# A change to a kernel

A Trainium2 kernel in raw Bass. Each change is traced through the code before it is run; then its result is given, and at the end why.

## The inputs

From the reference program:

~~~python
kernel_name = 'mk_lm_tower_d1_tok_ids2048_r4_417db0'
~~~

The reference program's inputs, by name, type and shape:

~~~text
x: int32 [32, 128]
L0_tok_weight: float32 [32000, 512]
L0_tok_lora_A: float32 [16, 32000]
L0_tok_lora_B: float32 [512, 16]
L0_tok_magnitude: float32 [512]
L0_attn_w_q: float32 [512, 512]
L0_attn_w_k: float32 [512, 512]
L0_attn_w_v: float32 [512, 512]
L0_attn_w_o: float32 [512, 512]
L0_ffn_Wr: float32 [8, 512]
L0_ffn_Wg: float32 [8, 352, 512]
L0_ffn_Wu: float32 [8, 352, 512]
L0_ffn_Wd: float32 [8, 512, 352]
L0_ffn_Wsg: float32 [704, 512]
L0_ffn_Wsu: float32 [704, 512]
L0_ffn_Wsd: float32 [512, 704]
~~~

## The kernel

This version passes the check below. Parts that the changes do not touch are left out, as marked.

~~~python
from contextlib import ExitStack
import concourse.bass as bass
from concourse import mybir
F32 = mybir.dt.float32
F32R = mybir.dt.float32r
BF16 = mybir.dt.bfloat16
I32 = mybir.dt.int32
U32 = mybir.dt.uint32
ALU = mybir.AluOpType
ACT = mybir.ActivationFunctionType
X_AXIS = mybir.AxisListType.X
P = 128
SEQS, T = 32, 128
D = 512
KT = D // P
HEADS, DH = 16, 32
GROUPS = P // DH
PER_GROUP = HEADS // GROUPS
VOCAB, RANK = 32000, 16
LORA_SCALE = 2.0
EXPERTS, TOP = 8, 2
LN_EPS = 1e-5
QUANT_MIN = 1e-5
QMAX = 127.0
ROUNDER = 1.5 * 2.0**23
CHUNK = 1000
CHUNKS = VOCAB // CHUNK
HALF = CHUNK // 2
SEQ_GROUP = 4
assert CHUNKS == SEQS
def after(eng, semaphore, value):
    if not isinstance(value, int) or value > 0:
        eng.wait_ge(semaphore, value)
def row(tile, i):
    return tile[:, bass.ds(i, 1), :].rearrange("p a d -> p (a d)")
def embed(nc, ids, table, table_t, lora_a, lora_a_t, lora_b_t, magnitude_t, attn_ws, H, wT, w_scale, S_bc, ident, ones):
    with ExitStack() as ctx:
        def sb(name, shape, dt=F32):
            return ctx.enter_context(nc.sbuf_tensor(name, shape, dt))
        def ps(name, shape):
            return ctx.enter_context(nc.psum_tensor(name, shape, F32))
        def sem(name):
            return ctx.enter_context(nc.semaphore(name))
# ... lines 44 to 46 left out
        rows_i = sb("rows_i", [P, SEQS], I32)
        a_rows = sb("a_rows", [P, SEQS, DH])
        a_group = sb("a_group", [P, P])
        a_group_t = sb("a_group_t", [P, P])
        b_rep = sb("b_rep", [P, D])
# ... lines 52 to 58 stand in the diff
        root = sb("root", [P, KT])
        half = sb("half", [P, KT])
        mag = sb("mag", [P, KT])
        col_scale = sb("col_scale", [P, KT])
# ... lines 63 to 68 stand in the diff
        misc_ps = ps("misc_ps", [P, 512])
# ... lines 70 to 76 stand in the diff
        b_hi, b_lo, a_hi, a_lo = sem("b_hi"), sem("b_lo"), sem("a_hi"), sem("a_lo")
        normed, added, squared, part_added, lora_free = sem("normed"), sem("added"), sem("squared"), sem("part_added"), sem("lora_free")
        grouped, group_turned, group_copied, lora_done = sem("grouped"), sem("group_turned"), sem("group_copied"), sem("lora_done")
        w_abs, w_tot, w_scaled, w_step = sem("w_abs"), sem("w_tot"), sem("w_scaled"), sem("w_step")
        rooted, scaled, diagonal, spread, norm_out = sem("rooted"), sem("scaled"), sem("diagonal"), sem("spread"), sem("norm_out")
        block = ctx.enter_context(nc.Block())
        trips = CHUNKS // 4
        w_f = [H[:, SEQS - (4 - n) * KT:SEQS - (3 - n) * KT, :] for n in range(4)]
        table_t_v = table_t.rearrange("(k p) v -> p k v", p=P)
        @block.sync
        def _(sp):
            sp.dma_start(ids_i[:, :], ids).then_inc(ids_in, 16)
            sp.wait_ge(operands_zeroed, 3)
            for r in range(3):
                sp.dma_start(b_f[32 * r:32 * r + RANK, :], lora_b_t).then_inc(b_in, 16)
            for j in range(GROUPS):
                sp.dma_start(b_rep[DH * j:DH * j + RANK, :], lora_b_t).then_inc(b_in, 16)
            sp.dma_start(mag[:, :], magnitude_t).then_inc(b_in, 16)
            sp.sem_inc(squared, 4 * KT)
            sp.sem_inc(a_lo, 4)
            with sp.Fori(0, trips) as g:
                for q in range(4):
                    c = g * 4 + q
                    sp.wait_ge(a_lo, c + 1)
                    for r in range(2):
                        sp.dma_start(a_f[32 * r:32 * r + RANK, q, :], lora_a[:, bass.ds(c * CHUNK, CHUNK)]).then_inc(a_in[q], 16)
                    sp.wait_ge(squared, (c + 1) * KT)
                    sp.dma_start(W[:, q, :, :], table_t_v[:, :, bass.ds(c * CHUNK, CHUNK)]).then_inc(w_in[q], 16)
        @block.gpsimd
        def _(pool):
            pool.memset(ident[:, :], 0.0).then_inc(id_zero, 1)
# ... lines 108 to 127 stand in the diff
        def _(act):
            for n in range(4):
                act.dma_start(w_f[n], attn_ws[n].rearrange("(k p) c -> p k c", p=P)).then_inc(attn_in, 16)
            act.sem_inc(added, 2)
            act.wait_ge(attn_in, 16 * 4)
            for n in range(4):
                act.activation(wT[n][:, :, :], w_f[n], ACT.Abs, accum_out=w_sum[:, n:n + 1]).then_inc(w_abs, 1)
            act.wait_ge(b_in, 16 * 8)
# ... lines 136 to 143 stand in the diff
                        act.wait_ge(part_added, c + 1)
                    act.wait_ge(added, c * KT + k + 3)
                    act.activation(W[:, q, k, :], W[:, q, k, :], ACT.Square, accum_out=part[:, q % 2, k:k + 1]).then_inc(squared, 1)
# ... lines 147 to 166 stand in the diff
            dve.memset(b_rep[:, :], 0.0).then_inc(operands_zeroed, 1)
            dve.memset(a_f[:, :, :], 0.0).then_inc(operands_zeroed, 1)
            dve.memset(total[:, :], 0.0).then_inc(const_ready, 1)
            dve.sem_inc(part_added, 2)
# ... lines 171 to 173 left out
            dve.tensor_scalar(wrap[:, :], ids_f[:, :], 0.0, float(VOCAB), ALU.is_lt, ALU.mult).then_inc(ids_step, 1)
            dve.wait_ge(ids_step, 2)
            dve.tensor_tensor(ids_f[:, :], ids_f[:, :], wrap[:, :], ALU.add).then_inc(ids_step, 1)
            dve.wait_ge(ids_step, 3)
            dve.tensor_scalar(ids_f[:, :], ids_f[:, :], 0.0, float(VOCAB - 1), ALU.max, ALU.min).then_inc(ids_step, 1)
            dve.wait_ge(ids_step, 4)
            dve.tensor_copy(rows_i[:, :], ids_f[:, :]).then_inc(ids_step, 1)
# ... lines 181 to 241 stand in the diff
            for k in range(KT):
                dve.tensor_scalar(diag[:, k, :], ident[:, :], col_scale[:, k:k + 1], None, ALU.mult).then_inc(diagonal, 1)
            dve.wait_ge(spread, 1)
            dve.tensor_copy(S_bc[:, :], misc_ps[:, :]).then_inc(norm_out, 1)
            dve.wait_ge(norm_out, 1)
        @block.tensor
# ... lines 248 to 254 stand in the diff
                for k in range(KT):
# ... lines 256 to 262 stand in the diff
                pe.transpose(turn_ps[:, 0:P], a_group[:, :], ident[:, :]).then_inc(group_turned, 1)
            def lora_rows(i, j, g):
                pe.wait_ge(group_copied, g + 1)
# ... lines 266 to 283 stand in the diff
                               skip_group_check=True)
            mm.then_inc(spread, 1)
class Live:
    def __init__(self, step, odd, back):
        self.i = step - back
        self.b = (odd + back) % 2
        self.yes = not isinstance(self.i, int) or 0 <= self.i < SEQS
        self.next = self.i + 1
def attend(nc, router_t, x2_dram, H, wT, w_scale, S_bc, ident, ones, gate_values, gate_experts):
    with ExitStack() as ctx:
        def sb(name, shape, dt=F32):
            return ctx.enter_context(nc.sbuf_tensor(name, shape, dt))
        def pair(name, shape, dt=F32):
            return [sb(f"{name}{i}", shape, dt) for i in range(2)]
        def ps(name, shape, dt=F32):
            return ctx.enter_context(nc.psum_tensor(name, shape, dt))
        def sem(name):
            return ctx.enter_context(nc.semaphore(name))
# ... lines 302 to 308 stand in the diff
        carried = sb("carried", [P, 6])
        carried_b = sb("carried_b", [P, 1])
        stats = sb("stats", [P, 6])
        moments = pair("moments", [P, 2])
        rstd = pair("rstd", [P, 2])
        y = pair("y", [P, D])
# ... lines 315 to 318 left out
        z = pair("z", [P, D])
        xq = pair("xq", [P, D], BF16)
        xqT = pair("xqT", [P, KT, T], BF16)
        diag = pair("diag_t", [P, P])
        scale_bc = sb("scale_bc", [P, T])
        QT = pair("QT", [P, KT, T])
        K_T = sb("K_T", [P, KT, T])
        KTx = pair("KTx", [P, KT, GROUPS, T])
        VX = pair("VX", [P, HEADS, DH + 1])
        rowmax = sb("rowmax", [P, HEADS])
        negmax = sb("negmax", [P, P], F32R)
# ... lines 330 to 333 left out
        attn = sb("attn", [P, D])
# ... lines 335 to 338 left out
        z2 = sb("z2", [P, D])
        aq = sb("aq", [P, D], BF16)
        aqT = sb("aqT", [P, KT, T], BF16)
# ... lines 342 to 344 left out
        x2 = pair("x2", [P, D])
        x2T = sb("x2T", [P, KT, T])
        neg_logit = sb("neg_logit", [P, 1])
        e_logit = sb("e_logit", [P, EXPERTS])
        e_sum = sb("e_sum", [P, 1])
        e_inv = sb("e_inv", [P, 1])
        gate = sb("gate", [P, EXPERTS])
        top_v = sb("top_v", [P, 8])
# ... lines 353 to 359 stand in the diff
                 " inv_done attn_done absmax2_done dequant2_done quant2_done o_scaled z2_done aq_done aq_turned aqT_done projected residual_done"
                 " stats2_done moments2_done eps2_added rstd2_done x2_done x2_turned x2T_done logits_done neg_logit_done e_done e_inv_done"
                 " gate_done top_v_done top_i_done gates_kept").split()
        s = {n: sem(n) for n in names}
        x2_out = [sem(f"x2_out{i}") for i in range(2)]
# ... lines 365 to 373 left out
        PROBS_BANK = (1, 0, 2, 1)
        def steps(eng, body):
            def run(k, odd):
                body(Live(k, odd, -2), Live(k, odd, -1), Live(k, odd, 0), Live(k, odd, 1), Live(k, odd, 2), Live(k, odd, 3))
            for k in range(FIRST, LOOP_FROM):
                run(k, k % 2)
            with eng.Fori(0, (LOOP_TO - LOOP_FROM) // 2) as pair_of_steps:
# ... lines 381 to 385 left out
        def _(sp):
            sp.dma_start(wr[:, :, :], router_t.rearrange("(k p) e -> p k e", p=P)).then_inc(w_in, 16)
            def body(norm, fit, proj, score, out, route):
                if route.yes:
                    sp.wait_ge(x2_done, route.next)
                    sp.dma_start(x2_dram[bass.ds(route.i * T, T), :], x2[route.b][:, :]).then_inc(x2_out[route.b], 16)
            steps(sp, body)
            for b in range(2):
# ... lines 394 to 413 stand in the diff
                    pool.wait_ge(rows_scaled, norm.next)
                if fit.yes:
                    pool.wait_ge(dequant_done, fit.next)
                    after(pool, spread_done, fit.i - 1)
                    pool.tensor_tensor(diag[fit.b][:, :], ident[:, :], dequant[fit.b][:, 0:1].to_broadcast([P, P]), ALU.mult).then_inc(diag_done, 1)
                    pool.wait_ge(diag_done, fit.next)
                if proj.yes:
                    pool.wait_ge(K_scaled, proj.next)
                    after(pool, scores_done, (proj.i - 1) * GROUPS)
                    for n, j in enumerate((1, 3)):
                        at = slice(DH * j, DH * (j + 1))
                        pool.tensor_tensor(KTx[proj.b][at, :, j, :], K_T[at, :, :], ones[at, :].unsqueeze(1).to_broadcast([DH, KT, T]),
                                           ALU.mult).then_inc(KTx_odd, 1)
                        pool.wait_ge(KTx_odd, proj.i * 2 + n + 1)
                if norm.yes:
                    pool.wait_ge(moments_done, norm.next)
                    after(pool, y_done, norm.i)
                    pool.tensor_tensor(rstd[norm.b][:, 0:1], moments[norm.b][:, 1:2], eps[:, :], ALU.add).then_inc(eps_added, 1)
                    pool.wait_ge(eps_added, norm.next)
                    pool.tensor_tensor(rstd[norm.b][:, 1:2], rstd[norm.b][:, 0:1], minus_half[:, :], ALU.pow).then_inc(rstd_done, 1)
# ... lines 434 to 443 left out
        def _(act):
            def body(norm, fit, proj, score, out, route):
# ... lines 446 to 453 left out
                if proj.yes:
# ... lines 455 to 457 left out
                    act.activation(VX[proj.b][:, :, 0:DH], bank[3][:, :].rearrange("p (h d) -> p h d", h=HEADS), ACT.Copy,
                                   scale=v_scale[proj.b][:, 0:1]).then_inc(V_done, 1)
# ... lines 460 to 463 left out
                if proj.yes:
                    act.wait_ge(K_scaled, proj.next)
                    after(act, scores_done, (proj.i - 1) * GROUPS)
                    for j in (0, 2):
                        at = slice(DH * j, DH * (j + 1))
# ... lines 469 to 473 left out
                if score.yes:
# ... lines 475 to 477 left out
                    for n in range(2):
                        act.wait_ge(shifted, score.i * GROUPS + 2 * n + 2)
                        after(act, prob_turned, score.i * GROUPS)
                        act.activation(prob[:, 2 * n:2 * n + 2, :], S[:, 2 * n:2 * n + 2, :], ACT.Exp).then_inc(exp_done, 1)
                if route.yes:
                    act.wait_ge(neg_logit_done, route.next)
                    after(act, gate_done, route.i)
                    act.activation(e_logit[:, :], bank[3][:, 0:EXPERTS], ACT.Exp, bias=neg_logit[:, 0:1], accum_out=e_sum[:, 0:1]).then_inc(e_done, 1)
                if score.yes:
                    for j in range(GROUPS):
                        act.wait_ge(prob_turned, score.i * GROUPS + j + 1)
                        after(act, heads_done, score.i * GROUPS)
                        act.activation(probT[:, j, :], bank[PROBS_BANK[j]][:, :], ACT.Copy).then_inc(probT_done, 1)
                if fit.yes:
                    act.wait_ge(xq_turned, fit.next)
                    after(act, v_done, fit.i - 1)
                    act.activation(xqT[fit.b][:, :, :], bank[0].bitcast(BF16)[:, 0:D].rearrange("p (k t) -> p k t", k=KT), ACT.Copy).then_inc(xqT_done, 1)
                    act.wait_ge(spread_done, fit.next)
                    after(act, K_scaled, fit.i)
                    act.activation(scale_bc[:, :], bank[3][:, 0:T], ACT.Copy).then_inc(scale_bc_done, 1)
# ... lines 498 to 507 stand in the diff
                dve.wait_ge(semaphore, value)
                dve.tensor_copy(carried[:, c:c + 1], carried_b[:, :])
            def body(norm, fit, proj, score, out, route):
                def row_maxima(j):
                    dve.wait_ge(scores_done, score.i * GROUPS + j + 1)
                    dve.tensor_reduce(rowmax[:, j * PER_GROUP:(j + 1) * PER_GROUP], S[:, j, :].rearrange("p (m t) -> p m t", m=PER_GROUP),
                                      X_AXIS, ALU.max).then_inc(max_done, 1)
                if out.yes:
                    dve.wait_ge(heads_done, out.next * GROUPS)
                    dve.reciprocal(inv_sum[:, :, :], S[:, :, 0:PER_GROUP * (DH + 1)].rearrange("p j (m d) -> p j m d", m=PER_GROUP)[:, :, :, DH]).then_inc(inv_done, 1)
                    dve.wait_ge(inv_done, out.next)
                    after(dve, z2_done, out.i)
                    heads = attn[:, :].rearrange("p (j m d) -> p j m d", j=GROUPS, m=PER_GROUP)
                    found = S[:, :, 0:PER_GROUP * (DH + 1)].rearrange("p j (m d) -> p j m d", m=PER_GROUP)[:, :, :, 0:DH]
                    dve.tensor_tensor(heads, found, inv_sum[:, :, :].unsqueeze(3).to_broadcast([P, GROUPS, PER_GROUP, DH]), ALU.mult).then_inc(attn_done, 1)
                bc = scale_bc[:, :].unsqueeze(1).to_broadcast([P, KT, T])
# ... lines 524 to 597 left out
                if out.yes:
                    dve.wait_ge(rstd2_done, out.next)
                    after(dve, x2_out[out.b], (out.i // 2) * 16 if isinstance(out.i, int) else (out.i - out.b) * 8)
                    dve.tensor_scalar(x2[out.b][:, :], row(H, out.i), moments2[:, 0:1], rstd2[:, 1:2], ALU.subtract, ALU.mult).then_inc(x2_done, 1)
                if route.yes:
# ... lines 603 to 605 left out
                    dve.tensor_scalar(gate[:, :], e_logit[:, :], e_inv[:, 0:1], None, ALU.mult).then_inc(gate_done, 1)
# ... lines 607 to 610 left out
                    dve.tensor_scalar(row(gate_values, route.i), top_v[:, 0:TOP], 1.0, None, ALU.mult).then_inc(gates_kept, 1)
                    dve.wait_ge(top_i_done, route.next)
                    dve.tensor_scalar(row(gate_experts, route.i), top_i[:, 0:TOP], 1.0, None, ALU.mult).then_inc(gates_kept, 1)
            steps(dve, body)
# ... lines 615 to 621 stand in the diff
                for k in range(KT):
                    mm = pe.transpose(to[:, k * T:(k + 1) * T], tile[:, k * P:(k + 1) * P], identity[:, :])
                return mm
            def body(norm, fit, proj, score, out, route):
                def project(k):
                    return pe.matmul(bank[2][:, :], aqT[:, k, :], wT[3][:, k, :], start=(k == 0), stop=(k == KT - 1))
                def shift(j):
                    pe.matmul(S[:, j, :], negmax_t[:, :], head_ones[:, j, :], start=False, stop=True, skip_group_check=True).then_inc(shifted, 1)
                def turn_probs(j):
                    for m in range(PER_GROUP):
                        mm = pe.transpose(bank[PROBS_BANK[j]][:, m * T:(m + 1) * T], prob[:, j, m * T:(m + 1) * T], ident[:, :])
                    mm.then_inc(prob_turned, 1)
                def heads(j):
                    pe.wait_ge(probT_done, score.i * GROUPS + j + 1)
                    for m in range(PER_GROUP):
                        mm = pe.matmul(S[:, j, m * (DH + 1):(m + 1) * (DH + 1)], probT[:, j, m * T:(m + 1) * T],
                                       VX[score.b][:, j * PER_GROUP + m, :], start=True, stop=True)
                    mm.then_inc(heads_done, 1)
                if proj.yes:
# ... lines 641 to 643 left out
                    for which, to, done in ((0, 0, q_done), (1, 2, k_done)):
                        for m in range(KT):
                            for k in range(KT):
                                mm = pe.matmul(bank[to][:, m * T:(m + 1) * T], wT[which][:, k, m * P:(m + 1) * P], xqT[proj.b][:, k, :],
# ... lines 648 to 652 left out
                if proj.yes:
                    pe.wait_ge(scale_bc_done, proj.next)
                    for k in range(KT):
                        mm = pe.matmul(bank[3][:, :], xqT[proj.b][:, k, :], wT[2][:, k, :], start=(k == 0), stop=(k == KT - 1))
# ... lines 657 to 670 left out
                if route.yes:
# ... lines 672 to 675 left out
                    for k in range(KT):
                        mm = pe.matmul(bank[3][:, 0:EXPERTS], x2T[:, k, :], wr[:, k, :], start=(k == 0), stop=(k == KT - 1))
# ... lines 678 to 731 left out
UP_COLS = KT * 2 * ROUTED_F
DOWN_COLS = len(F_TILES) * D
PACKED = UP_COLS + DOWN_COLS
PIECES = ((0, UP_COLS // 2), (UP_COLS // 2, UP_COLS), (UP_COLS, PACKED))
BLOCK = 2 * P
# ... lines 737 to 740 left out
def experts(nc, packed, x2_dram, slot_token, y_dram, out, H, ident, ones, gate_values, gate_experts):
    with ExitStack() as ctx:
        def sb(name, shape, dt=F32):
            return ctx.enter_context(nc.sbuf_tensor(name, shape, dt))
        def ps(name, shape, dt=F32):
            return ctx.enter_context(nc.psum_tensor(name, shape, dt))
        def sem(name):
            return ctx.enter_context(nc.semaphore(name))
        w_stage = sb("w_stage", [P, PACKED])
        w_hi = [sb(f"w_hi{i}", [P, PACKED], F32R) for i in range(2)]
        w_lo = [sb(f"w_lo{i}", [P, PACKED], F32R) for i in range(2)]
        xr = [sb(f"xr{i}", [P, 2, D]) for i in range(2)]
        xT_hi = [sb(f"xT_hi{i}", [P, KT, BLOCK], F32R) for i in range(2)]
        xT_lo = [sb(f"xT_lo{i}", [P, KT, BLOCK], F32R) for i in range(2)]
# ... lines 755 to 773 left out
        before = early(comb[1], 0, E, SEQS)
# ... lines 775 to 789 left out
        xT_ps = ps("xT_ps", [P, KT, BLOCK])
# ... lines 791 to 796 left out
        w_hi_done = [sem(f"w_hi_done{i}") for i in range(3)]
        w_lo_done = [sem(f"w_lo_done{i}") for i in range(3)]
        rows_in = [sem(f"rows_in{i}") for i in range(2)]
        rows_gathered = [sem(f"rows_gathered{i}") for i in range(2)]
        x_turned, xT_hi_done, xT_lo_done = sem("x_turned"), sem("xT_hi_done"), sem("xT_lo_done")
        up_done, silu_done, h_done, h_hi_done, h_lo_done = sem("up_done"), sem("silu_done"), sem("h_done"), sem("h_hi_done"), sem("h_lo_done")
# ... lines 803 to 807 left out
        C_FROM = B_FROM + ROUTED_BLOCKS
# ... lines 809 to 883 left out
        def _(pool):
# ... lines 885 to 891 left out
            pool.affine_select(out=below[:, :], in_=below[:, :], compare_op=ALU.is_gt, fill=0.0, base=0, pattern=[[1, P]],
                               channel_multiplier=-1).then_inc(masked, 1)
# ... lines 894 to 902 left out
            for r in range(ROUTED_BLOCKS):
                n = B_FROM + r
                pool.wait_ge(x_turned, n - 1)
                for a in range(2):
                    pool.indirect_dma_start(out=xr[n % 2][:, a, :], out_offset=None, in_=x2_dram,
                                            in_offset=bass.IndirectOffsetOnAxis(ap=slot_tokens[:, 2 * r + a:2 * r + a + 1], axis=0)).then_inc(rows_gathered[n % 2], 16)
            pool.wait_ge(y_stored, 16 * ROUTED_BLOCKS)
            for i in range(SEQS):
                after(pool, combined, (i - 1) * TOP)
                for t in range(TOP):
                    pool.indirect_dma_start(out=comb[i % 2][:, t, :], out_offset=None, in_=y_dram,
                                            in_offset=bass.IndirectOffsetOnAxis(ap=slot_i[:, t * SEQS + i:t * SEQS + i + 1], axis=0)).then_inc(comb_in[i % 2], 16)
        @block.scalar
        def _(act):
# ... lines 917 to 929 left out
            def body(n, odd, kind, kind_before, kind_after):
# ... lines 931 to 934 left out
                buffer = w_buffer(1 - odd, kind_after) if new else None
                if new:
                    act.wait_ge(up_done, n * 3)
                    weights_hi(w, 0, buffer)
                    weights_hi(w, 1, buffer)
                for j, (_, f) in enumerate(F_TILES):
                    act.wait_ge(up_done, n * 3 + j + 1)
# ... lines 942 to 945 left out
                    act.activation(h_hi[odd][0:f, j, :], h[0:f, j, :], ACT.Copy).then_inc(h_hi_done, 1)
                take_y(n - 1, kind_before)
                if new:
                    act.wait_ge(down_done, n * 2)
                    weights_hi(w, 2, buffer)
            turned_hi(0, 0)
            for piece in range(3):
                weights_hi(0, piece, 0)
# ... lines 954 to 959 stand in the diff
                nonlocal step
                step += 1
                ins.then_inc(counted, 1)
                dve.wait_ge(counted, step)
            for t in range(TOP):
                choice = gate_experts[:, :, t].unsqueeze(1).to_broadcast([P, E, SEQS])
                did(dve.tensor_tensor(hot[t], expert_no, choice, ALU.is_equal))
            did(dve.tensor_tensor(chosen, hot[0], hot[1], ALU.add))
# ... lines 968 to 971 left out
            for e in range(E):
                did(dve.tensor_tensor_scan(upto[:, e, :], in_seq[:, e, :], zeros[:, e, :], 0.0, ALU.add, ALU.add))
            did(dve.tensor_scalar(count[:, 0, :], upto[:, :, SEQS - 1], float(BLOCK - 1), None, ALU.add))
            did(dve.tensor_copy(count_i[:, 0, :], count[:, 0, :]))
# ... lines 976 to 985 stand in the diff
            did(dve.tensor_tensor(upto, upto, before, ALU.add))
            did(dve.tensor_tensor(upto, upto, starts[:, 0, :].unsqueeze(2).to_broadcast([P, E, SEQS]), ALU.add))
            for t in range(TOP):
                did(dve.tensor_tensor(hot[t], hot[t], upto, ALU.mult))
                did(dve.tensor_reduce(slot_f[:, 0, t * SEQS:(t + 1) * SEQS], hot[t].rearrange("p e s -> p s e"), X_AXIS, ALU.add))
            did(dve.tensor_copy(slot_i[:, :], slot_f[:, 0, :]))
            did(dve.tensor_scalar(tile_i[:, 0, :], slot_i[:, :], P.bit_length() - 1, None, ALU.logical_shift_right))
            did(dve.tensor_copy(tile_f[:, 0, :], tile_i[:, 0, :]))
            did(dve.tensor_scalar(tile_f[:, 0, :], tile_f[:, 0, :], float(1 - P * SLOT_TILES), None, ALU.mult))
# ... lines 995 to 1008 stand in the diff
                    after(dve, y_stored, (n - B_FROM) * 16)
                    dve.tensor_copy(y[:, 0, :], down_ps[0][:, :]).then_inc(y_taken, 1)
                elif kind:
                    first = 0 if kind == "A" else C_FROM
                    for r in range(2):
                        i = (n - first) * 2 + r
                        dve.wait_ge(down_done, n * 2 + r + 1)
                        dve.tensor_tensor(row(H, i), row(H, i), down_ps[r][:, :], ALU.add).then_inc(y_taken, 1)
            def combine(i, odd):
                dve.wait_ge(comb_in[odd], (i - odd) * TOP * 8 + TOP * 16)
                for t in range(TOP):
                    if t:
                        dve.wait_ge(combined, i * TOP + t)
                    dve.scalar_tensor_tensor(out=row(H, i), in0=comb[odd][:, t, :], scalar=gate_values[:, bass.ds(i, 1), t],
                                             in1=row(H, i), op0=ALU.mult, op1=ALU.add).then_inc(combined, 1)
            def body(n, odd, kind, kind_before, kind_after):
                if kind_after:
                    turned_lo(n + 1, 1 - odd)
                new = kind_after == "B" or (kind, kind_after) == ("B", "C")
                w = w_of(n + 1, kind_after) if new else None
                buffer = w_buffer(1 - odd, kind_after) if new else None
                if new:
                    weights_lo(w, 0, buffer)
                    weights_lo(w, 1, buffer)
                for j, (_, f) in enumerate(F_TILES):
                    dve.wait_ge(silu_done, n * 3 + j + 1)
                    after(dve, h_lo_done, (n - 1) * 3 + j + 1)
                    dve.tensor_tensor(h[0:f, j, :], act_g[0:f, j, :], up_ps[j][0:f, BLOCK:2 * BLOCK], ALU.mult).then_inc(h_done, 1)
                    dve.wait_ge(h_hi_done, n * 3 + j + 1)
                    dve.tensor_tensor(h_lo[odd][0:f, j, :], h[0:f, j, :], h_hi[odd][0:f, j, :].bitcast(F32), ALU.subtract).then_inc(h_lo_done, 1)
                take_y(n - 1, kind_before)
                if new:
                    weights_lo(w, 2, buffer)
                if kind == "C" and kind_before == "C":
                    dve.wait_ge(y_taken, n * 2)
# ... lines 1044 to 1052 stand in the diff
            for i in range(SEQS - 2, SEQS):
                combine(i, i % 2)
        @block.tensor
        def _(pe):
# ... lines 1057 to 1061 left out
            def three(out, a_hi, a_lo, b_hi, b_lo, first, last):
                pe.matmul(out, a_hi, b_hi, start=first, stop=False)
                pe.matmul(out, a_hi, b_lo, start=False, stop=False)
                return pe.matmul(out, a_lo, b_hi, start=False, stop=last)
            def up(n, odd, w, buffer):
                pe.wait_ge(xT_lo_done, n + 1)
                pe.wait_ge(w_lo_done[0], w + 1)
                pe.wait_ge(w_lo_done[1], w + 1)
                for j, (start, f) in enumerate(F_TILES):
                    after(pe, h_done, (n - 1) * 3 + j + 1)
                    for half in range(2):
                        for k in range(KT):
                            c = k * 2 * ROUTED_F + half * ROUTED_F + start
                            mm = three(up_ps[j][0:f, half * BLOCK:(half + 1) * BLOCK], w_hi[buffer][:, c:c + f], w_lo[buffer][:, c:c + f],
                                       xT_hi[odd][:, k, :], xT_lo[odd][:, k, :], k == 0, k == KT - 1)
                    mm.then_inc(up_done, 1)
            def down(n, odd, w, buffer):
                pe.wait_ge(h_lo_done, n * 3 + 3)
                pe.wait_ge(w_lo_done[2], w + 1)
                for r in range(2):
                    after(pe, y_taken, n * 2)
                    for j, (_, f) in enumerate(F_TILES):
                        c = UP_COLS + j * D
                        mm = three(down_ps[r][:, :], h_hi[odd][0:f, j, r * P:(r + 1) * P], h_lo[odd][0:f, j, r * P:(r + 1) * P],
# ... lines 1086 to 1093 left out
            def turn(n, odd, kind):
# ... lines 1095 to 1101 left out
                for r in range(2):
                    for k in range(KT):
                        mm = pe.transpose(xT_ps[:, k, r * P:(r + 1) * P], xr[odd][:, r, k * P:(k + 1) * P], ident[:, :])
# ... lines 1105 to 1108 left out
def tower(nc, a, out):
# ... lines 1110 to 1112 left out
    with ExitStack() as ctx:
        def sb(name, shape, dt=F32):
            return ctx.enter_context(nc.sbuf_tensor(name, shape, dt))
        H = sb("H", [P, SEQS, D])
        ident, ones = sb("ident", [P, P]), sb("ones", [P, P])
        gate_values, gate_experts = sb("gate_values", [P, SEQS, TOP]), sb("gate_experts", [P, SEQS, TOP])
        with ExitStack() as attention:
            wT = [attention.enter_context(nc.sbuf_tensor(f"wT_{n}", [P, KT, D], BF16)) for n in "qkvo"]
            w_scale = attention.enter_context(nc.sbuf_tensor("w_scale", [P, 4], F32))
# ... lines 1122 to 1162 left out
~~~

## The check

Each version is built for the chip and then run in the instruction-level simulator with its race detector on. The run must end, and the outputs must be finite and agree with the reference within bounds. A version can fail by a data race, a semaphore race, a deadlock, NaN or inf, wrong values, a read of memory that it has not written, or a refusal by the build. The simulator fills memory that was never written with NaN and refuses most reads of bytes that still belong to an earlier tile.

## Change 1, to the kernel above

~~~diff
--- before.py
+++ after.py
@@ -52,7 +52,7 @@
         b_f = sb("b_f", [96, D])
         b_split = sb("b_split", [96, D], F32R)
         a_f = sb("a_f", [64, 4, CHUNK])
-        a_split = [sb(f"a_split{i}", [96, CHUNK], F32R) for i in range(2)]
+        a_split = [sb(f"a_split{i}", [96, CHUNK], F32R) for i in range(4)]
         W = sb("W", [P, 4, KT, CHUNK])
         part = sb("part", [P, 2, KT])
         total = sb("total", [P, KT])
@@ -63,6 +63,7 @@
         diag = sb("diag", [P, KT, P])
         w_sum = sb("w_sum", [P, 4])
         w_inv = sb("w_inv", [P, 4])
+        minus_rounder = sb("minus_rounder", [P, 1])
         norm_ps = [ps(f"norm_ps{i}", [P, 2, 512]) for i in range(2)]
         lora_ps = [ps(f"lora_ps{i}", [P, 512]) for i in range(2)]
         turn_ps = ps("turn_ps", [P, 512])
@@ -70,7 +71,7 @@
         ids_in, ids_step = sem("ids_in"), sem("ids_step")
         rows_zeroed, operands_zeroed, const_ready, id_zero = sem("rows_zeroed"), sem("operands_zeroed"), sem("const_ready"), sem("id_zero")
         b_in = sem("b_in")
-        gathered, rows_ready = sem("gathered"), sem("rows_ready")
+        gathered = [sem(f"gathered{j}") for j in range(SEQ_GROUP)]
         a_in = [sem(f"a_in{i}") for i in range(4)]
         w_in = [sem(f"w_in{i}") for i in range(4)]
         attn_in = sem("attn_in")
@@ -108,20 +109,36 @@
             pool.memset(ones[:, :], 1.0).then_inc(const_ready, 1)
             pool.memset(a_rows[:, :, :], 0.0).then_inc(rows_zeroed, 1)
             pool.memset(half[:, :], 0.5).then_inc(const_ready, 1)
+            pool.memset(minus_rounder[:, :], -ROUNDER).then_inc(const_ready, 1)
             pool.wait_ge(id_zero, 1)
             pool.affine_select(out=ident[:, :], in_=ident[:, :], compare_op=ALU.not_equal, fill=1.0, base=0,
                                pattern=[[-1, P]], channel_multiplier=1).then_inc(const_ready, 1)
+            def gather(i):
+                if i == SEQS - 4 * KT:
+                    pool.wait_ge(w_step, 8)
+                after(pool, gathered[i % SEQ_GROUP], 32 * (i // SEQ_GROUP))
+                at = bass.IndirectOffsetOnAxis(ap=rows_i[:, i:i + 1], axis=0)
+                pool.indirect_dma_start(out=H[:, i, :], out_offset=None, in_=table, in_offset=at).then_inc(gathered[i % SEQ_GROUP], 16)
+                pool.indirect_dma_start(out=a_rows[:, i, 0:RANK], out_offset=None, in_=lora_a_t, in_offset=at).then_inc(gathered[i % SEQ_GROUP], 16)
+            def low_part(c):
+                pool.wait_ge(a_hi, c + 1)
+                pool.wait_ge(a_lo, 4 + c)
+                pool.tensor_tensor(a_split[c % 4][64:96, :], a_f[0:32, c % 4, :], a_split[c % 4][0:32, :].bitcast(F32),
+                                   ALU.subtract).then_inc(a_lo, 1)
             pool.wait_ge(ids_step, 5)
             pool.wait_ge(rows_zeroed, 1)
-            for i in range(SEQS):
-                if i == SEQS - 4 * KT:
-                    pool.wait_ge(w_step, 12)
-                at = bass.IndirectOffsetOnAxis(ap=rows_i[:, i:i + 1], axis=0)
-                pool.indirect_dma_start(out=H[:, i, :], out_offset=None, in_=table, in_offset=at).then_inc(gathered, 16)
-                pool.indirect_dma_start(out=a_rows[:, i, 0:RANK], out_offset=None, in_=lora_a_t, in_offset=at).then_inc(gathered, 16)
-                if i % SEQ_GROUP == SEQ_GROUP - 1:
-                    pool.wait_ge(gathered, 32 * (i + 1))
-                    pool.sem_inc(rows_ready, 1)
+            for i in range(SEQ_GROUP):
+                gather(i)
+            pool.wait_ge(const_ready, 5)
+            low_part(0)
+            ahead = SEQ_GROUP + 2
+            for i in range(SEQ_GROUP, ahead):
+                gather(i)
+            for c in range(CHUNKS):
+                if c + 1 < CHUNKS:
+                    low_part(c + 1)
+                if c + ahead < SEQS:
+                    gather(c + ahead)
             pool.wait_ge(part_added, 2 + CHUNKS)
             pool.tensor_tensor(root[:, :], total[:, :], half[:, :], ALU.pow).then_inc(rooted, 1)
         @block.scalar
@@ -136,8 +153,8 @@
             act.activation(b_split[:, :], b_f[:, :], ACT.Copy, scale=LORA_SCALE).then_inc(b_hi, 1)
             def high_part(c, g, q):
                 act.wait_ge(a_in[q], (g + 1) * 32)
-                act.wait_ge(normed, (c + 1) * KT)
-                act.activation(a_split[q % 2][0:64, :], a_f[:, q, :], ACT.Copy).then_inc(a_hi, 1)
+                after(act, normed, 2 * KT + (c - 3) * KT)
+                act.activation(a_split[q][0:64, :], a_f[:, q, :], ACT.Copy).then_inc(a_hi, 1)
             def squares(c, q, first, last):
                 for k in range(first, last):
                     if k == 0:
@@ -147,20 +164,29 @@
             def copy_group(g):
                 act.wait_ge(group_turned, g + 1)
                 act.activation(a_group_t[:, :], turn_ps[:, 0:P], ACT.Copy).then_inc(group_copied, 1)
-            def trip(g, last):
+            def ternary(n):
+                act.activation(w_f[n], w_f[n], ACT.Copy, bias=ROUNDER, scale=w_inv[:, n:n + 1]).then_inc(w_step, 1)
+                act.wait_ge(w_step, n * 2 + 1)
+                act.activation(wT[n][:, :, :], w_f[n], ACT.Sign, bias=minus_rounder[:, :]).then_inc(w_step, 1)
+            def trip(g, first, last):
                 for q in range(4):
                     c = g * 4 + q
                     squares(c, q, 0, 1)
-                    if not (last and q == 3):
-                        high_part(c + 1, g + (q + 1) // 4, (q + 1) % 4)
+                    if not (last and q >= 2):
+                        high_part(c + 2, g + (q + 2) // 4, (q + 2) % 4)
                     squares(c, q, 1, KT)
-                if not last:
-                    copy_group(g + 1)
+                    if first:
+                        ternary(q)
+                    if q == 1:
+                        copy_group(g)
             high_part(0, 0, 0)
-            copy_group(0)
-            with act.Fori(0, trips - 1) as g:
-                trip(g, False)
-            trip(trips - 1, True)
+            high_part(1, 0, 1)
+            act.wait_ge(const_ready, 5)
+            act.wait_ge(w_scaled, 2)
+            trip(0, True, False)
+            with act.Fori(0, trips - 2) as g:
+                trip(g + 1, False, False)
+            trip(trips - 1, False, True)
         @block.vector
         def _(dve):
             dve.memset(b_f[:, :], 0.0).then_inc(operands_zeroed, 1)
@@ -181,61 +207,48 @@
             dve.wait_ge(b_hi, 1)
             dve.scalar_tensor_tensor(out=b_split[32:64, :], in0=b_f[32:64, :], scalar=LORA_SCALE, in1=b_split[32:64, :].bitcast(F32),
                                      op0=ALU.mult, op1=ALU.subtract).then_inc(b_lo, 1)
-            def low_part(c, q):
-                dve.wait_ge(a_hi, c + 1)
-                dve.tensor_tensor(a_split[q % 2][64:96, :], a_f[0:32, q, :], a_split[q % 2][0:32, :].bitcast(F32),
-                                  ALU.subtract).then_inc(a_lo, 1)
-            def add_products(c, g, q, first, last):
-                for k in range(first, last):
-                    if k == 0:
-                        dve.wait_ge(w_in[q], (g + 1) * 16)
-                    dve.wait_ge(normed, 2 * KT + c * KT + k + 1)
-                    w = W[:, q, k, :].rearrange("p (h n) -> p h n", h=2)
-                    dve.tensor_tensor(w, w, norm_ps[k % 2][:, :, 0:HALF], ALU.add).then_inc(added, 1)
+            def add_products(c, g, q, k):
+                if k == 0:
+                    dve.wait_ge(w_in[q], (g + 1) * 16)
+                dve.wait_ge(normed, 2 * KT + c * KT + k + 1)
+                w = W[:, q, k, :].rearrange("p (h n) -> p h n", h=2)
+                dve.tensor_tensor(w, w, norm_ps[k % 2][:, :, 0:HALF], ALU.add).then_inc(added, 1)
             def add_part(c, q):
                 dve.wait_ge(squared, 4 * KT + (c + 1) * KT)
                 dve.wait_ge(part_added, c + 2)
                 dve.tensor_tensor(total[:, :], total[:, :], part[:, q % 2, :], ALU.add).then_inc(part_added, 1)
             def group_rows(g):
-                dve.wait_ge(rows_ready, g + 1)
+                for rows in gathered:
+                    dve.wait_ge(rows, (g + 1) * 32)
                 after(dve, group_turned, g)
                 dve.tensor_scalar(a_group[:, :].rearrange("p (s r) -> p s r", s=SEQ_GROUP), a_rows[:, bass.ds(g * SEQ_GROUP, SEQ_GROUP), :],
                                   LORA_SCALE, None, ALU.mult).then_inc(grouped, 1)
             def add_lora(i, j):
                 dve.wait_ge(lora_done, i + 1)
                 dve.tensor_tensor(row(H, i), row(H, i), lora_ps[j % 2][:, :], ALU.add).then_inc(lora_free, 1)
-            def trip(g, last):
+            def trip(g, first):
                 for q in range(4):
                     c = g * 4 + q
-                    add_products(c, g, q, 0, 3)
-                    if not (last and q == 3):
-                        low_part(c + 1, (q + 1) % 4)
-                    add_products(c, g, q, 3, KT)
-                    add_lora(c, q)
-                    if q:
-                        add_part(c - 1, q - 1)
-                    if q == 2 and not last:
-                        group_rows(g + 1)
-                add_part(g * 4 + 3, 3)
-            dve.wait_ge(const_ready, 4)
-            low_part(0, 0)
+                    for k in range(KT):
+                        add_products(c, g, q, k)
+                        if q == 3 and k < 2:
+                            add_lora(g * 4 + k, k)
+                        if q == 0 and k < 2 and not first:
+                            add_lora(g * 4 + k - 2, k)
+                    if q == 1:
+                        group_rows(g)
+                    if q or not first:
+                        add_part(c - 1, (q - 1) % 4)
+            dve.wait_ge(const_ready, 5)
             dve.wait_ge(w_tot, 1)
             dve.tensor_scalar(w_scale[:, :], misc_ps[:, 0:4], 1.0 / (D * D), QUANT_MIN, ALU.mult, ALU.max).then_inc(w_scaled, 1)
             dve.wait_ge(w_scaled, 1)
             dve.reciprocal(w_inv[:, :], w_scale[:, :]).then_inc(w_scaled, 1)
-            dve.wait_ge(w_scaled, 2)
-            for n in range(4):
-                dve.tensor_scalar(w_f[n], w_f[n], w_inv[:, n:n + 1], ROUNDER, ALU.mult, ALU.add).then_inc(w_step, 1)
-            for n in range(4):
-                dve.wait_ge(w_step, n + 1)
-                dve.tensor_scalar(w_f[n], w_f[n], -ROUNDER, 1.0, ALU.add, ALU.min).then_inc(w_step, 1)
-            for n in range(4):
-                dve.wait_ge(w_step, 4 + n + 1)
-                dve.tensor_scalar(wT[n][:, :, :], w_f[n], -1.0, None, ALU.max).then_inc(w_step, 1)
-            group_rows(0)
+            trip(0, True)
             with dve.Fori(0, trips - 1) as g:
-                trip(g, False)
-            trip(trips - 1, True)
+                trip(g + 1, False)
+            for k in range(2):
+                add_lora(SEQS - 2 + k, k)
             dve.wait_ge(rooted, 1)
             dve.tensor_tensor(col_scale[:, :], root[:, :], mag[:, :], ALU.mult).then_inc(scaled, 1)
             dve.wait_ge(scaled, 1)
@@ -248,7 +261,7 @@
         def _(pe):
             pe.sem_inc(normed, 2 * KT)
             pe.sem_inc(lora_free, 2)
-            pe.wait_ge(const_ready, 4)
+            pe.wait_ge(const_ready, 5)
             pe.wait_ge(b_lo, 1)
             def products(c, q):
                 pe.wait_ge(a_lo, 4 + c + 1)
@@ -256,7 +269,7 @@
                     pe.wait_ge(added, c * KT + k + 1)
                     for h in range(2):
                         mm = pe.matmul(norm_ps[k % 2][:, h, 0:HALF], b_split[:, k * P:(k + 1) * P],
-                                       a_split[q % 2][:, h * HALF:(h + 1) * HALF], start=True, stop=True)
+                                       a_split[q][:, h * HALF:(h + 1) * HALF], start=True, stop=True)
                     mm.then_inc(normed, 1)
             def turn_group(g):
                 pe.wait_ge(grouped, g + 1)
@@ -266,18 +279,18 @@
                 pe.wait_ge(lora_free, i + 1)
                 pe.matmul(lora_ps[j % 2][:, :], a_group_t[DH * j:DH * (j + 1), :], b_rep[DH * j:DH * (j + 1), :],
                           start=True, stop=True).then_inc(lora_done, 1)
-            def trip(g, last):
+            def trip(g):
                 for q in range(4):
                     products(g * 4 + q, q)
-                    lora_rows(g * 4 + q, q, g)
-                if not last:
-                    turn_group(g + 1)
+                    if q == 1:
+                        turn_group(g)
+                    for j in ((), (), (0, 1), (2, 3))[q]:
+                        lora_rows(g * 4 + j, j, g)
             pe.wait_ge(w_abs, 4)
             pe.matmul(misc_ps[:, 0:4], ones[:, :], w_sum[:, :], start=True, stop=True).then_inc(w_tot, 1)
-            turn_group(0)
+            trip(0)
             with pe.Fori(0, trips - 1) as g:
-                trip(g, False)
-            trip(trips - 1, True)
+                trip(g + 1)
             for k in range(KT):
                 pe.wait_ge(diagonal, k + 1)
                 mm = pe.matmul(misc_ps[:, k * P:(k + 1) * P], ones[:, :], diag[:, k, :], start=(k == 0), stop=(k == KT - 1),
@@ -302,7 +315,6 @@
         wr = sb("wr", [P, KT, EXPERTS])
         ident_b = sb("ident_b", [P, P], BF16)
         head_ones = sb("head_ones", [P, GROUPS, PER_GROUP * T], F32R)
-        head_ones_f = sb("head_ones_f", [P, GROUPS * PER_GROUP, T])
         eps = sb("eps", [P, 1])
         minus_half = sb("minus_half", [P, 1])
         qk_scale = sb("qk_scale", [P, 1])
@@ -353,7 +365,7 @@
         top_i = sb("top_i", [P, 8], U32)
         S = ps("S", [P, GROUPS, 512])
         bank = [ps(f"bank{i}", [P, 512]) for i in range(4)]
-        w_in, const, const_step = sem("wr_in"), sem("const2"), sem("const2_step")
+        w_in, pool_const, dve_const = sem("wr_in"), sem("pool_const"), sem("dve_const")
         names = ("rows_scaled stats_done moments_done eps_added rstd_done y_done absmax_done dequant_done quant_done v_scaled z_done xq_done"
                  " diag_done xq_turned xqT_done spread_done scale_bc_done q_done QT_done k_done K_scaled KTx_even KTx_odd v_done V_done"
                  " scores_done max_done neg_hi neg_lo neg_turned neg_t_done shifted exp_done prob_turned probT_done heads_done"
@@ -394,20 +406,12 @@
                 sp.wait_ge(x2_out[b], 16 * SEQS // 2)
         @block.gpsimd
         def _(pool):
-            pool.memset(eps[:, :], LN_EPS).then_inc(const, 1)
-            pool.memset(minus_half[:, :], -0.5).then_inc(const, 1)
+            pool.memset(eps[:, :], LN_EPS).then_inc(pool_const, 1)
+            pool.memset(minus_half[:, :], -0.5).then_inc(pool_const, 1)
             for b in range(2):
-                pool.memset(VX[b][:, :, DH:DH + 1], 1.0).then_inc(const, 1)
-                pool.memset(KTx[b][:, :, :, :], 0.0).then_inc(const, 1)
-            pool.memset(head_ones_f[:, :, :], 0.0).then_inc(const_step, 1)
-            pool.wait_ge(const_step, 1)
-            for n in range(2):
-                pool.affine_select(out=head_ones_f[:, :, :], in_=head_ones_f[:, :, :], compare_op=ALU.not_equal, fill=1.0,
-                                   base=-n * HEADS, pattern=[[-1, HEADS], [0, T]], channel_multiplier=1).then_inc(const_step, 1)
-                pool.wait_ge(const_step, 2 + n)
-            pool.tensor_copy(ident_b[:, :], ident[:, :]).then_inc(const, 1)
-            pool.tensor_copy(head_ones[:, :, :].rearrange("r a b -> r (a b)"), head_ones_f[:, :, :].rearrange("r a b -> r (a b)")).then_inc(const, 1)
-            pool.wait_ge(const, 11)
+                pool.memset(VX[b][:, :, DH:DH + 1], 1.0).then_inc(pool_const, 1)
+            pool.tensor_copy(ident_b[:, :], ident[:, :]).then_inc(pool_const, 1)
+            pool.wait_ge(pool_const, 5)
             def body(norm, fit, proj, score, out, route):
                 if norm.yes:
                     pool.tensor_tensor(row(H, norm.i), row(H, norm.i), S_bc[:, :], ALU.mult).then_inc(rows_scaled, 1)
@@ -498,10 +502,15 @@
             steps(act, body)
         @block.vector
         def _(dve):
-            dve.tensor_scalar(qk_scale[:, :], w_scale[:, 0:1], w_scale[:, 1:2], DH**-0.5, ALU.mult, ALU.mult).then_inc(const, 1)
-            dve.memset(carried_b[:, :], 0.0).then_inc(const, 1)
-            dve.memset(negmax[:, 2 * HEADS:P].bitcast(F32), 0.0).then_inc(const, 1)
-            dve.wait_ge(const, 11)
+            dve.tensor_scalar(qk_scale[:, :], w_scale[:, 0:1], w_scale[:, 1:2], DH**-0.5, ALU.mult, ALU.mult).then_inc(dve_const, 1)
+            dve.memset(carried_b[:, :], 0.0).then_inc(dve_const, 1)
+            dve.memset(negmax[:, 2 * HEADS:P].bitcast(F32), 0.0).then_inc(dve_const, 1)
+            for b in range(2):
+                dve.memset(KTx[b][:, :, :, :], 0.0).then_inc(dve_const, 1)
+            dve.tensor_tensor(head_ones[:, :, :].rearrange("r j (m t) -> r (j m) t", m=PER_GROUP), ident[:, 0:HEADS].unsqueeze(2).to_broadcast([P, HEADS, T]),
+                              ident[:, HEADS:2 * HEADS].unsqueeze(2).to_broadcast([P, HEADS, T]), ALU.add).then_inc(dve_const, 1)
+            dve.wait_ge(dve_const, 6)
+            dve.wait_ge(pool_const, 5)
             carriers = (residual_done, stats2_done, rows_scaled, stats_done, gate_done, top_v_done)
             def carry(semaphore, value):
                 c = carriers.index(semaphore)
@@ -615,7 +624,8 @@
             dve.wait_ge(gates_kept, 2 * SEQS)
         @block.tensor
         def _(pe):
-            pe.wait_ge(const, 11)
+            pe.wait_ge(pool_const, 5)
+            pe.wait_ge(dve_const, 6)
             pe.wait_ge(w_in, 16)
             T1, X2T_BANK, Q_BANK, V_BANK = 0, 1, 2, 3
             def turn(to, tile, identity):
@@ -954,6 +964,14 @@
             each_block(act, body)
         @block.vector
         def _(dve):
+            def turned_lo(n, odd):
+                dve.wait_ge(xT_hi_done, n + 1)
+                after(dve, up_done, (n - 1) * 3)
+                dve.tensor_tensor(xT_lo[odd][:, :, :], xT_ps[:, :, :], xT_hi[odd][:, :, :].bitcast(F32), ALU.subtract).then_inc(xT_lo_done, 1)
+            def weights_lo(w, piece, buffer):
+                a, b = PIECES[piece]
+                dve.wait_ge(w_hi_done[piece], w + 1)
+                dve.tensor_tensor(w_lo[buffer][:, a:b], w_stage[:, a:b], w_hi[buffer][:, a:b].bitcast(F32), ALU.subtract).then_inc(w_lo_done[piece], 1)
             dve.wait_ge(made, 5)
             step = 0
             def did(ins):
@@ -976,10 +994,13 @@
             did(dve.tensor_scalar(count_i[:, 0, :], count_i[:, 0, :], BLOCK.bit_length() - 1, None, ALU.logical_shift_right))
             did(dve.tensor_copy(blocks[:, 0, :], count_i[:, 0, :]))
             did(dve.tensor_tensor_scan(ends[:, 0, :], blocks[:, 0, :], zeros[:, 0, 0:E], 0.0, ALU.add, ALU.add))
+            turned_lo(0, 0)
             did(dve.tensor_tensor(block_no, block_no, ends[:, 0, :].unsqueeze(1).to_broadcast([P, ROUTED_BLOCKS, E]), ALU.is_ge))
             did(dve.tensor_reduce(block_f[:, 0, :], block_no, X_AXIS, ALU.add))
             did(dve.tensor_scalar(block_f[:, 0, :], block_f[:, 0, :], float(E - 1), None, ALU.min))
             dve.tensor_copy(block_expert[:, :], block_f[:, 0, :]).then_inc(blocks_known, 1)
+            weights_lo(0, 0, 0)
+            weights_lo(0, 1, 0)
             did(dve.tensor_tensor(starts[:, 0, :], ends[:, 0, :], blocks[:, 0, :], ALU.subtract))
             did(dve.tensor_scalar(starts[:, 0, :], starts[:, 0, :], float(BLOCK), None, ALU.mult))
             did(dve.tensor_tensor(upto, upto, in_seq, ALU.subtract))
@@ -995,14 +1016,6 @@
             did(dve.scalar_tensor_tensor(out=tile_f[:, 0, :], in0=slot_f[:, 0, :], scalar=float(SLOT_TILES), in1=tile_f[:, 0, :],
                                          op0=ALU.mult, op1=ALU.add))
             dve.tensor_copy(table_i[:, :], tile_f[:, 0, :]).then_inc(plan, 1)
-            def turned_lo(n, odd):
-                dve.wait_ge(xT_hi_done, n + 1)
-                after(dve, up_done, (n - 1) * 3)
-                dve.tensor_tensor(xT_lo[odd][:, :, :], xT_ps[:, :, :], xT_hi[odd][:, :, :].bitcast(F32), ALU.subtract).then_inc(xT_lo_done, 1)
-            def weights_lo(w, piece, buffer):
-                a, b = PIECES[piece]
-                dve.wait_ge(w_hi_done[piece], w + 1)
-                dve.tensor_tensor(w_lo[buffer][:, a:b], w_stage[:, a:b], w_hi[buffer][:, a:b].bitcast(F32), ALU.subtract).then_inc(w_lo_done[piece], 1)
             def take_y(n, kind):
                 if kind == "B":
                     dve.wait_ge(down_done, n * 2 + 1)
@@ -1044,9 +1057,7 @@
                     if not isinstance(n, int) or n > C_FROM + 1:
                         for r in range(2):
                             combine((n - (C_FROM + 1)) * 2 + r, r)
-            turned_lo(0, 0)
-            for piece in range(3):
-                weights_lo(0, piece, 0)
+            weights_lo(0, 2, 0)
             each_block(dve, body)
             take_y(N - 1, "C")
             dve.wait_ge(y_taken, 2 * N)
~~~

### Trace

1. Hunks in order.
- embed buffers: `a_split` goes from 2 to 4 copies; `minus_rounder` [P,1] is new; `gathered` becomes four semaphores; `rows_ready` goes.
- embed Pool: gathers run six rows ahead; `low_part` moves here from DVE; const count becomes 5.
- embed ACT: `high_part` runs two chunks ahead into `a_split[q]`; `ternary` moves here from DVE; `copy_group(g)` sits at q == 1; trip 0 is peeled.
- embed DVE: `add_products` takes one k; `add_lora`, `group_rows` and `add_part` move; trip 0 is peeled; the tail changes.
- embed PE: `a_split[q]`, `turn_group(g)` after q == 1, lora rows in pairs.
- attend: `const` splits into `pool_const` (5) and `dve_const` (6); `head_ones` and the KTx memsets move to DVE; `head_ones_f` goes.
- experts DVE: `turned_lo`/`weights_lo` are defined earlier and called between the planning steps.

2. Does `const_ready` reach 5? Pool adds `ones`, `half`, `minus_rounder` and the `ident` select; DVE adds `total`. That is 5, and every printed waiter in embed asks for 5.

3. Does the growth fit? Per partition: H 65,536; W 64,000; a_f 16,000; a_split 16,000; wT 16,384; a_rows 4,096; b_rep, b_f and b_split 6,144; S_bc and diag 4,096; ident, ones, a_group and a_group_t 2,048; small ones about 2 KiB. This is near 196,000 bytes, well under the roughly 208 KiB usable. PSUM holds 4 + 2 + 1 + 1 = 8 banks, unchanged.

4. The `a_split` ring. `high_part(c)` waits `normed` at `2 * KT + (c - 3) * KT`. For c = 4 that is 12, the seed 8 plus products(0), the last reader of copy 0. For c = 0 and 1 the value is at most 0 and is skipped; those copies are fresh. For c = 31 it is 120, products(27). `low_part(c)` waits `a_hi` c + 1, so it inherits this ordering.

5. Can `a_lo` be met by the wrong increments? SP seeds 4, and `pool.wait_ge(a_lo, 4 + c)` makes each low part follow the seed and its predecessor. SP reloads `a_f[.., q]` for c at `a_lo` c + 1, meaning low_part(c-4) is done. c = 4 needs 5, low_part(0); c = 31 needs 32, low_part(27). Both ACT and Pool have read the slot by then.

6. Is the Pool operand legal? Inputs are on partitions 0–31 and output on 64–95. The Trainium skill's GPSIMD page says each core works on its own 16 partitions for elementwise work, but states no rule that refuses an output with another start partition. Both memories are SBUF, and Pool already wrote an F32R tensor in the old `head_ones` copy. Some doubt stays here.

7. Gathers. `gather(i)` waits `gathered[i % 4]` at 32 * (i // 4), so the semaphore has one pair of DMAs in flight. `group_rows(g)` waits all four at (g + 1) * 32, covering both DMAs of rows 4g to 4g + 3. Rows 0–5 go before the loop; c = 0 issues row 6, c = 25 issues row 31. Row 16 comes at c = 10, after `w_step` 8, and `w_f` starts at H row 16. ACT runs all four `ternary` calls in trip 0, giving 2 * 4 = 8.

8. Ternary values. Copy yields w * inv + ROUNDER, rounded to an integer offset; Sign with bias -ROUNDER gives -1, 0 or 1, equal to the old clamp. `act.wait_ge(w_step, n * 2 + 1)` orders the read after the write, and `w_scaled` 2 precedes it. `minus_rounder` is covered by `const_ready` 5.

9. The lora cycle. PE in trip g runs products 4g and 4g+1, the turn, products 4g+2, lora 4g and 4g+1, products 4g+3, lora 4g+2 and 4g+3. Lora i waits `lora_free` i + 1 with seed 2, so lora 4g needs add_lora(4g-2), done by DVE at q = 0, k = 0. Lora 4g+2 needs add_lora(4g), done at q = 3, k = 0, behind only the first matmuls of products(4g+3). The first trip needs just the seed. ACT's `copy_group(g)` follows squares(4g+1) and needs `group_rows(g)`, which DVE runs after adding that chunk and before add_part(4g). `a_group_t` is rewritten after `group_turned` g + 1, behind earlier lora matmuls, which complete in program order. No cycle. DVE's tail takes add_lora(30) and (31), completing 32.

10. `add_part`, old form: each trip did chunks 4g to 4g+2 through `if q:` and ended with `add_part(g * 4 + 3, 3)`. That gives 8 * 4 = 32. With `dve.sem_inc(part_added, 2)` the total is 34, exactly what Pool's `part_added, 2 + CHUNKS` needs.

11. New form: `if q or not first: add_part(c - 1, (q - 1) % 4)`. Trip 0 at q = 1, 2, 3 does chunks 0, 1, 2. Trip 1 at c = 4..7 does 3..6. Trip 7 at c = 28..31 does 27..30. Is chunk 31 added in the tail? After the Fori come only the `add_lora(SEQS - 2 + k, k)` calls, then `dve.wait_ge(rooted, 1)`. There is no add_part(31). Count: 31 calls plus seed 2 = 33.

12. Does Pool's wait drop to match? The line `pool.wait_ge(part_added, 2 + CHUNKS)` is context and asks 2 + 32 = 34. `add_part` is the only printed increment besides the seed. The waits before the end do not starve: `add_part(c)` waits c + 2 and squares(31) waits 32, both available. So the stop comes exactly at this Pool wait. Pool never issues `root ... .then_inc(rooted, 1)`, and DVE waits on `rooted` for ever, so `col_scale`, `diagonal` and `S_bc` never follow.

13. Later places, briefly. `pool_const`: eps, minus_half, two VX, ident_b = 5. `dve_const`: qk_scale, carried_b, negmax, two KTx, head_ones = 6. PE and DVE wait on both; Pool touches KTx after `K_scaled`, which DVE reaches after its own waits, as far as the printed lines show. `head_ones` row p is 1 where p = h or p = h + 16, as the two selects gave. In experts the moved low parts carry their own waits, `xT_hi_done` and `w_hi_done`.

14. Weighing. The missing thirty-second add is certain on every schedule: 33 against 34 at Pool, then DVE on `rooted`. It lies in the first phase, before any output. The partition shift on Pool is a lesser risk of an earlier refusal. The forecast is a hang.

Verdict before the run: it deadlocks (chance of passing: 3 in 100).

### Result

The version deadlocked.

~~~text
DeadlockException: Deadlock detected!
simulate(): machine quiescent with 28 timeline(s) still parked — deadlock:
  core 0 I-1184: parked on SemWait { wait: SyncWait { sync_type: semaphore, id: 139, ant_name: Some("diagonal"), wait_mode: sem_ge_imm, wait_value: Some(1), wait_reg: None }, receive_overhead_ns: 29 }
  core 0 I-1197: parked on SemWait { wait: SyncWait { sync_type: semaphore, id: 97, ant_name: Some("barrier_Pool_Activation_PE_DVE_SP_release"), wait_mode: sem_ge_imm, wait_value: Some(1), wait_reg: None }, receive_overhead_ns: 4 }
  core 0 I-1203: parked on SemWait { wait: SyncWait { sync_type: semaphore, id: 97, ant_name: Some("barrier_Pool_Activation_PE_DVE_SP_release"), wait_mode: sem_ge_imm, wait_value: Some(1), wait_reg: None }, receive_overhead_ns: 0 }
  core 0 I-457: parked on SemWait { wait: SyncWait { sync_type: semaphore, id: 127, ant_name: Some("part_added"), wait_mode: sem_ge_imm, wait_value: Some(34), wait_reg: None }, receive_overhead_ns: 35 }
  core 0 I-965: parked on SemWait { wait: SyncWait { sync_type: semaphore, id: 137, ant_name: Some("rooted"), wait_mode: sem_ge_imm, wait_value: Some(1), wait_reg: None }, receive_overhead_ns: 7 }
[cut]
~~~

## Trying a fix

Steps 10 to 12 found it: Pool is parked on `part_added` 34, but the peeled trip, the loop and the tail together give 31 adds plus the seed, 33. `rooted` 1 and `diagonal` 1 follow from it. The tail needs `add_part(CHUNKS - 1, 3)`; lowering 34 would drop the last chunk's squares.

~~~diff
--- before.py
+++ after.py
@@ -250,4 +250,5 @@
             for k in range(2):
                 add_lora(SEQS - 2 + k, k)
+            add_part(CHUNKS - 1, 3)
             dve.wait_ge(rooted, 1)
             dve.tensor_tensor(col_scale[:, :], root[:, :], mag[:, :], ALU.mult).then_inc(scaled, 1)
~~~

The added call waits for `squared` 144, the seed 16 plus 32 * 4 squares, and for `part_added` 33, both reachable; it raises the count to 34. No space is added. What remains is what the stop hid: the moved `turned_lo` and `weights_lo` calls may write bytes that planning views still use, since the layout lines are left out, and rounding on ACT may move values. A pass is more likely than not. Chance of passing: 80 in 100.

The patched version passed the check.

The pass confirms that one more `add_part` call lets the kernel end with outputs within bounds; the patched version was not run on a chip. The patch cures the fault: chunk 31's squares now enter `total` before Pool's `pow`. It adds no order beyond what Pool's unchanged wait already asked and gives up no part of the change. The forecast's risk in the moved `turned_lo` and `weights_lo` calls, a guess at left-out lines, did not show. The printed lines show no other place to mend.

## Why change 1 failed

The deciding rule comes from the code: a wait on a count that no increment reaches never ends. A chip would hang too, not run; the Trainium skill's page on debugging hangs lists unsatisfiable semaphore waits as a cause.

Before the change, `add_part(g * 4 + 3, 3)` closed every trip, the last one included, so no chunk's squares were left for a later trip or for the tail.

The trace in hindsight. The forecast was right, and for the right cause. Step 11 decided it by counting the calls over the peeled trip, the loop and the tail; step 12 followed the shortfall to `rooted`.

Step 9 is false at "The first trip needs just the seed": with the seed of 2, lora rows 2 and 3 wait `lora_free` for 3 and 4, so they need add_lora(0) and add_lora(1). DVE issues those at q == 3, so no cycle follows.

The doubt left in step 6 is settled for the checker: the build accepted Pool's partition shift, and the patched version passed with it. Step 13 leaned on left-out lines for the `KTx` order; the check found no race there in the patched version.

To carry over. When a loop's last-chunk work is moved into the next trip as `c - 1`, count the calls over the peeled first trip, the loop and the tail, add any seed, and compare the total with every wait on that semaphore.
